# A change to a kernel

A Trainium2 kernel in Tile for eight cores. Each change is traced through the code before it is run; then its result is given, and at the end why.

## The inputs

From the reference program:

~~~python
kernel_name = 'mk_decoder_preln_d1_seqx_r4_b7de1d'
~~~

The reference program's inputs, by name, type and shape, before any split over the cores:

~~~text
x: bfloat16 [2, 512, 1024]
ctx_4096: bfloat16 [2, 1024, 1024]
L0_attn_W_in: bfloat16 [4096, 1024]
L0_attn_conv_w: bfloat16 [2048, 4]
L0_attn_conv_b: bfloat16 [2048]
L0_attn_Wx: bfloat16 [96, 2048]
L0_attn_dt_ln_w: bfloat16 [64]
L0_attn_b_ln_w: bfloat16 [16]
L0_attn_c_ln_w: bfloat16 [16]
L0_attn_Wdt: bfloat16 [2048, 64]
L0_attn_dt_bias: bfloat16 [2048]
L0_attn_A: bfloat16 [2048, 16]
L0_attn_D_param: bfloat16 [2048]
L0_attn_W_out: bfloat16 [1024, 2048]
L0_xattn_x1_scale: bfloat16 [1]
L0_xattn_x1_zp: bfloat16 [1]
L0_xattn_x2_scale: bfloat16 [1]
L0_xattn_x2_zp: bfloat16 [1]
L0_ffn_w_gate: bfloat16 [2752, 1024]
L0_ffn_w_up: bfloat16 [2752, 1024]
L0_ffn_w_down: bfloat16 [1024, 2752]
~~~

## The kernel

This version passes the check below. Parts that the changes do not touch are left out, as marked.

~~~python
from contextlib import ExitStack
import concourse.bass as bass
import concourse.tile as tile
from concourse import mybir
BF = mybir.dt.bfloat16
F16 = mybir.dt.float16
F32 = mybir.dt.float32
U8 = mybir.dt.uint8
ALU = mybir.AluOpType
ACT = mybir.ActivationFunctionType
AX = mybir.AxisListType
ALL = [list(range(8))]
# ... lines 13 to 31 left out
def kernel(tc: tile.TileContext, ins: dict, outs: list) -> None:
    nc = tc.nc
    V, S, G, T = nc.vector, nc.scalar, nc.gpsimd, nc.tensor
    out = outs[0]
    pid = nc.partition_id()
    q = pid % 4
    b4 = (pid // 4) * 4
    es = ExitStack()
    P = es.enter_context(tc.sbuf_pool(name="P", bufs=1))
# ... lines 41 to 45 left out
    psT = es.enter_context(tc.psum_pool(name="psT", bufs=2))
    def bank():
        return psA.tile([128, 512], F32, name="bank")
    def ybank():
        return psY.tile([128, 512], F32, name="ybank")
    def tbank(dt=BF):
        return psT.tile([128, 1024], dt, name="tbank")
    def bcast(stream, dst, src, pattern="R p f -> S p R f", kind="repeat"):
        with tc.collective(replica_groups=ALL, shared_outs=[dst], sems=1, stream=stream) as cc:
            inc = cc.remote_dma_broadcast_einops(dst, src, remote_sem=cc.sems[0], **{kind: pattern})
            cc.wait_inc(cc.sems[0], inc, acquire=[dst])
    ident = P.tile([128, 128], BF, name="ident")
    ident16 = P.tile([128, 128], F16, name="ident16")
    ones = P.tile([128, 128], BF, name="ones")
    mhalf = P.tile([128, 8], F32, name="mhalf")
    nmagic = P.tile([128, 1], F32, name="nmagic")
    qs_b = P.tile([128, 4], BF, name="qs_b")
    qs = P.tile([128, 4], F32, name="qs")
    qinv = P.tile([128, 4], F32, name="qinv")
    nzp = P.tile([128, 2], F32, name="nzp")
    s12 = P.tile([128, 1], F32, name="s12")
    s11 = P.tile([128, 1], F32, name="s11")
    A_sb = P.tile([128, 4, 16], F32, name="A_sb")
    vecs = P.tile([128, 12], F32, name="vecs")
    diagD = P.tile([128, 4, 128], BF, name="diagD")
    wdtT = P.tile([64, 4, 128], BF, name="wdtT")
    dtT = P.tile([64, 512], BF, name="dtT")
    bcn = P.tile([128, 4, 32], BF, name="bcn")
    CT = P.tile([16, 512], BF, name="CT")
    u = P.tile([128, 4, 512], BF, name="u")
# ... lines 76 to 83 stand in the diff
    for y in ys:
        V.memset(y[:], 0.0)
    V.memset(nmagic[:], -MAGIC)
    G.affine_select(out=ident[:], in_=ones[:], compare_op=ALU.is_equal, fill=0.0, base=0,
                    pattern=[[-1, 128]], channel_multiplier=1)
    S.preload_act_table_set("silu_and_others")
# ... lines 90 to 120 stand in the diff
    def load_ctx(k):
        nc.sync.dma_start(out=craw[k][:], in_=ctx[0, k * 128:(k + 1) * 128, :])
    def load_gu(raw, nm):
        nc.sync.dma_start(out=raw[:, 0:2, :], in_=ins[nm][0:256, :].rearrange("(i p) k -> p i k", p=128))
        nc.sync.dma_start(out=raw[0:88, 2, :], in_=ins[nm][256:344, :])
    cw_b = R.tile([128, 4, 4], BF, name="cw_b")
    vec_b = R.tile([12, 128], BF, name="vec_b")
    wx_b = R.tile([96, 512], BF, name="wx_b")
    wdt_b = R.tile([128, 4, 64], BF, name="wdt_b")
# ... lines 130 to 138 stand in the diff
    nc.gpsimd.dma_start(out=vec_b[4:8, :], in_=ins["L0_attn_dt_bias"].ap().rearrange("(c p) -> c p", p=128))
    nc.gpsimd.dma_start(out=vec_b[8:12, :], in_=ins["L0_attn_D_param"].ap().rearrange("(c p) -> c p", p=128))
    for i, nm in enumerate(("x1_scale", "x1_zp", "x2_scale", "x2_zp")):
        nc.sync.dma_start(out=qs_b[:, i:i + 1], in_=ins["L0_xattn_" + nm][:].partition_broadcast(128))
# ... lines 143 to 163 stand in the diff
            V.tensor_scalar(ve[:], mv[:, 1:2], 1e-5, None, op0=ALU.add)
        else:
            V.tensor_scalar(ve[:], mv[:, 1:2], 1e-5, s2, op0=ALU.add, op1=ALU.mult)
        rs = pool.tile([128, 1], F32, name="rs" + tag)
        G.tensor_tensor(rs[:], ve[:], mhalf[:, 0:1], op=ALU.pow)
        return rs
# ... lines 170 to 192 stand in the diff
            pin[c] = bank()
        for k in range(8):
            T.matmul(pin[c][:, hf * 256:(hf + 1) * 256], wT[c][:, k, :], xT[:, k, hf * 256:(hf + 1) * 256],
                     start=(k == 0), stop=(k == 7))
    def evac_up(c):
# ... lines 198 to 263 stand in the diff
    def scale_fin(am, n, w, tag):
        if n > 1:
            V.tensor_reduce(am[0:w, n:n + 1], am[0:w, 0:n], axis=AX.X, op=ALU.max)
        a = am[0:w, n:n + 1] if n > 1 else am[0:w, 0:1]
        sw = RW.tile([128, 1], F32, name="sw" + tag)
        V.tensor_scalar(sw[0:w, :], a, 1.0 / 127.0, 1e-8, op0=ALU.mult, op1=ALU.max)
        iw = RW.tile([128, 1], F32, name="iw" + tag)
        V.reciprocal(iw[0:w, :], sw[0:w, :])
# ... lines 272 to 360 stand in the diff
    gate_silu(1, pg1)
    ms = R2.tile([128, 12], F32, name="ms")
    V.tensor_reduce(ms[:, 0:4], sq[:, :, 0:64], axis=AX.X, op=ALU.add)
    V.tensor_scalar(ms[:, 0:4], ms[:, 0:4], 1.0 / 64, 1e-6, op0=ALU.mult, op1=ALU.add)
    rss = R2.tile([128, 12], F32, name="rss")
    G.tensor_tensor(rss[:, 0:4], ms[:, 0:4], mhalf[:, 0:4], op=ALU.pow)
    V.tensor_reduce(ms[:, 4:12].rearrange("p (j h) -> p j h", j=4),
# ... lines 368 to 406 stand in the diff
                    bcw[:].rearrange("p (h n) -> p h n", h=2).unsqueeze(1).to_broadcast([128, 4, 2, 16]), op=ALU.mult)
    V.tensor_tensor(bcn[:], pss3[:, :, 64:96], sc[:].rearrange("p j h n -> p j (h n)"), op=ALU.mult)
    ptc = tbank()
    for j in range(4):
        T.transpose(ptc[0:16, j * 128:(j + 1) * 128], bcn[:, j, 16:32], ident[:])
    for n0, n1 in ((1, 2), (2, 4), (4, 8), (8, 12), (12, 16)):
        for j in range(4):
            G.affine_select(out=dB[:, j, n0:n1, :],
# ... lines 415 to 432 stand in the diff
            T.matmul(py[c][:], diagD[:, c, :], u[:, c, :], start=True, stop=False)
        pb = bank()
        for j in range(4):
# ... lines 436 to 508 stand in the diff
        O = O_es.enter_context(tc.sbuf_pool(name="O", bufs=1, side="right", reuse_waits="tile"))
# ... lines 510 to 520 stand in the diff
            po.append(bank())
        for hf in range(2):
            T.matmul(po[hf][:], ident[:], xo[:, hf * 512:(hf + 1) * 512], start=True, stop=False)
    def out_proj(c):
        for hf in range(2):
            for s in range(4):
                m = T.matmul(po[hf][:].rearrange("p (r o) -> p r o", r=4),
# ... lines 528 to 590 stand in the diff
            nk = min(8, nblk - k0)
            pt = tbank(dt)
            for k in range(nk):
                T.transpose(pt[:, k * 128:(k + 1) * 128], src[:, (k0 + k) * 128:(k0 + k + 1) * 128], idt[:])
# ... lines 595 to 600 stand in the diff
        V.bn_stats(st[:, hf, :], po[hf][:])
    mv = Q.tile([128, 2], F32, name="mv2")
    V.bn_aggr(mv[:], st[:])
    rs = pow_rs(mv, Q, "2", s11[:])
    nb2 = Q.tile([128, 2], F32, name="nb2")
    V.tensor_scalar(nb2[:, 1:2], mv[:, 0:1], -1.0, None, op0=ALU.mult)
    V.tensor_scalar(nb2[:, 0:1], nb2[:, 1:2], rs[:], qs[:, 1:2], op0=ALU.mult, op1=ALU.add)
    xq8 = Q.tile([128, 1024], U8, name="xq8")
    xq = Q.tile([128, 1024], BF, name="xq", tag="xi")
    V.tensor_scalar(xq8[:, 0:512], po[0][:], rs[:], nb2[:, 0:1], op0=ALU.mult, op1=ALU.add)
    S.activation(xq8[:, 512:1024], po[1][:], ACT.Identity, bias=nb2[:, 0:1], scale=rs[:])
    V.tensor_scalar(xq[:, 0:512], xq8[:, 0:512], qs[:, 1:2], None, op0=ALU.subtract)
    S.activation(xq[:, 512:1024], xq8[:, 512:1024], ACT.Identity, bias=nzp[:, 0:1])
    for hf in range(2):
        S.copy(x1[:, hf * 512:(hf + 1) * 512], po[hf][:])
    xqT = Q.tile([128, 1024], BF, name="xqT", tag="xT")
    def evac_plain(dst):
        def f(eng, o, src, w):
            (V.tensor_copy if eng is V else S.copy)(dst[:, o:o + w], src)
        return f
    def evac_magic(dst):
        def f(eng, o, src, w):
            if eng is V:
                V.tensor_scalar(dst[:, o:o + w], src, MAGIC, None, op0=ALU.subtract)
            else:
                S.activation(dst[:, o:o + w], src, ACT.Identity, bias=nmagic[:])
        return f
    transpose_rows(xq, 8, BF, ident, evac_plain(xqT))
    xx = Q.tile([128, 1032], F32, name="x2")
    halves = (xx[:, 0:512], xx[:, 516:1028])
    mm = Q.tile([128, 4], F32, name="mm")
    st = Q.tile([128, 2, 6], F32, name="st3")
    for hf in range(2):
        ps = bank()
        for k in range(8):
            m = T.matmul(ps[:], xqT[:, k * 128:(k + 1) * 128], ctxq[:, k, hf * 512:(hf + 1) * 512], start=(k == 0), stop=(k == 7))
        xh = halves[hf]
        V.scalar_tensor_tensor(xh, ps[:], s12[:], x1[:, hf * 512:(hf + 1) * 512], op0=ALU.mult, op1=ALU.add)
        V.bn_stats(st[:, hf, :], xh)
# ... lines 640 to 647 stand in the diff
    c3 = Q.tile([128, 4], F32, name="c3")
    V.tensor_reduce(mm[:, 0:1], xx[:, 516:1029], axis=AX.X, op=ALU.max)
    V.tensor_reduce(mm[:, 1:2], xx[:, 515:1028], axis=AX.X, op=ALU.min)
# ... lines 651 to 660 stand in the diff
        ix = Q.tile([128, 1], F32, name="ix" + tag)
        V.reciprocal(ix[:], sx[:])
        return sx, ix
    V.tensor_tensor(mm[:, 2:3], mv[:, 0:1], mm[:, 1:2], op=ALU.subtract)
    V.scalar_tensor_tensor(mm[:, 3:4], mm[:, 0:1], mv[:, 0:1], mm[:, 2:3], op0=ALU.subtract, op1=ALU.max)
    sx = Q.tile([128, 1], F32, name="sx3")
    V.tensor_scalar(sx[:], mm[:, 3:4], c3[:, 1:2], 1e-8, op0=ALU.mult, op1=ALU.max)
    ix = Q.tile([128, 1], F32, name="ix3")
    V.reciprocal(ix[:], sx[:])
    a3 = Q.tile([128, 2], F32, name="a3")
    V.tensor_tensor(a3[:, 0:1], rs[:], ix[:], op=ALU.mult)
    V.tensor_scalar(a3[:, 1:2], c3[:, 0:1], a3[:, 0:1], MAGIC, op0=ALU.mult, op1=ALU.add)
    x16 = Q.tile([128, 1024], F16, name="x16")
    V.tensor_scalar(x16[:, 0:512], halves[0], a3[:, 0:1], a3[:, 1:2], op0=ALU.mult, op1=ALU.add)
# ... lines 675 to 681 stand in the diff
        pg = bank()
        for k in range(8):
            T.matmul(pg[:, 0:344], xiT[:, k * 128:(k + 1) * 128], wg[:, r, k * 344:(k + 1) * 344], start=(k == 0), stop=(k == 7))
        sgm = Q.tile([128, 344], F32, name="sgm", bufs=2)
        S.activation(sgm[:], pg[:, 0:344], ACT.Silu, scale=sx[:])
        for a, b in (((0, 256), (256, 344)) if r == 7 else ((0, 344),)):
            pu = bank()
            for k in range(8):
                m = T.matmul(pu[:, a:b], xiT[:, k * 128:(k + 1) * 128], wu[:, r, k * 344 + a:k * 344 + b],
                             start=(k == 0), stop=(k == 7))
            hv = h[:, r * 344 + a:r * 344 + b]
# ... lines 693 to 709 stand in the diff
    with tc.collective(replica_groups=ALL, shared_outs=[og[:, f, :, :] for f in range(4)], sems=4, stream="out") as cc:
        for f in range(4):
            ps = bank()
            for k in range(22):
                T.matmul(ps[:, 0:256].rearrange("p (r o) -> p r o", r=2), hT[:, k * 128:(k + 1) * 128],
                         wd[:, 2 * f:2 * f + 2, k * 128:(k + 1) * 128], start=(k == 0), stop=(k == 21))
            cs = slice(f * 256, (f + 1) * 256)
            V.scalar_tensor_tensor(o[:, cs], ps[:, 0:256], sh[:], halves[f // 2][:, f % 2 * 256:f % 2 * 256 + 256],
                                   op0=ALU.mult, op1=ALU.add)
            inc = cc.remote_dma_broadcast_einops(og[:, f, :, :], o[:, cs], remote_sem=cc.sems[f], repeat="R p f -> S p R f")
            cc.wait_inc(cc.sems[f], inc, acquire=[og[:, f, :, :]])
            (nc.sync if f % 2 else nc.scalar).dma_start(out=of[:, :, cs], in_=og[:, f, :, :])
    es.close()
~~~

## The check

Each version is built for the chip and then run in the instruction-level simulator with its race detector on. The run must end, and the outputs must be finite and agree with the reference within bounds. A version can fail by a data race, a semaphore race, a deadlock, NaN or inf, wrong values, a read of memory that it has not written, or a refusal by the build. The simulator fills memory that was never written with NaN and refuses most reads of bytes that still belong to an earlier tile. Tile gives a tile its slot at its first write; tiles of one tag take their slots in the order in which the code first writes them, while other ready work may be reordered; a deadlock over slots is found when the kernel is built.

## Change 1, to the kernel above

~~~diff
--- before.py
+++ after.py
@@ -76,8 +76,10 @@
     gate = P.tile([128, 4, 512], BF, name="gate")
     xo = P.tile([128, 1024], BF, name="xo")
     yrecv = [P.tile([128, 8, 128], BF, name=f"yrecv{c}") for c in range(4)]
-    wg = P.tile([128, 8, 8 * 344], BF, name="wg")
     ys = [P.tile([128, 2, 512], BF, name=f"ys{i}") for i in range(2)]
+    snds = {}
+    def new_snd(tag):
+        snds[tag] = P.tile([128, 2816], BF, name="snd_" + tag, tag="snd", bufs=2)
     ctxq = XP.tile([128, 8, 1024], BF, name="ctxq")
     V.memset(ones[:], 1.0)
     V.memset(mhalf[:], -0.5)
@@ -90,31 +92,33 @@
     PE_E, ACT_E, DVE_E, POOL_E, SP_E = (mybir.EngineType.PE, mybir.EngineType.Activation, mybir.EngineType.DVE,
                                         mybir.EngineType.Pool, mybir.EngineType.SP)
     def keep_warm(n):
-        ps = ybank()
+        ps = bank()
         for _ in range(n):
             m = T.matmul(ps[:].rearrange("p (a t) -> p a t", a=4), ones[:], ones[:].unsqueeze(1).to_broadcast([128, 4, 128]), start=True, stop=True)
         return m
     RW_es, P2_es = ExitStack(), ExitStack()
-    RW = RW_es.enter_context(tc.sbuf_pool(name="RW", bufs=1))
+    RW = RW_es.enter_context(tc.sbuf_pool(name="RW", bufs=1, side="right"))
+    raw_g = RW.tile([128, 3, 1024], BF, name="raw_g", tag="gd", bufs=1)
     raw_u = RW.tile([128, 3, 1024], BF, name="raw_u")
-    raw_d = RW.tile([128, 2752], BF, name="raw_d")
     R2 = P2_es.enter_context(tc.sbuf_pool(name="PRE2", bufs=1, side="right"))
     xT = R2.tile([128, 8, 512], BF, name="xT")
     wTg = R2.tile([128, 4, 8, 128], BF, name="wTg")
     raw_o = R2.tile([128, 2048], BF, name="raw_o")
+    craw67 = [R2.tile([128, 1024], BF, name=f"craw{k}") for k in (6, 7)]
     R = PRE_es.enter_context(tc.sbuf_pool(name="PRE", bufs=1))
     x_sb = R.tile([128, 4, 1024], BF, name="x_sb")
-    xns = [R.tile([128, 1024], BF, name=f"xn{i}") for i in range(2)]
-    dconv = R.tile([128, 2, 4, 128], BF, name="dconv")
+    xns = [R.tile([128, 1024], BF, name=f"xn{i}") for i in range(4)]
+    dconv = R.tile([128, 3, 4, 128], BF, name="dconv")
     up = [R.tile([128, 516], BF, name=f"up{c}") for c in range(4)]
-    wi = [R.tile([128, 1024], BF, name=f"wi{c}", tag="wi", bufs=4) for c in range(8)]
+    wi = [R.tile([128, 1024], BF, name=f"wi{c}") for c in range(8)]
     wT = [R.tile([128, 8, 128], BF, name=f"wT{c}") for c in range(4)]
-    raw_g = R.tile([128, 3, 1024], BF, name="raw_g")
-    craw = [R.tile([128, 1024], BF, name=f"craw{k}", tag="craw", bufs=4) for k in range(8)]
-    acc = [R.tile([128, 512], F32, name=f"acc{c}") for c in range(2)]
+    craw = [R.tile([128, 1024], BF, name=f"craw{k}") for k in range(6)] + craw67
+    acc = R.tile([128, 512], F32, name="acc")
     ms_all = tc.manual_schedule(engines={PE_E, ACT_E, DVE_E, POOL_E, SP_E})
     ms_all.__enter__()
     x, W_in, ctx = ins["x"], ins["L0_attn_W_in"], ins["ctx_4096"]
+    def load_x(j):
+        nc.sync.dma_start(out=x_sb[:, j, :], in_=x[0, j * 128:(j + 1) * 128, :])
     def load_wi(c):
         row = (c // 4) * 2048 + (c % 4) * 128
         nc.sync.dma_start(out=wi[c][:], in_=W_in[bass.ds(q * 512 + row, 128), :])
@@ -130,9 +134,11 @@
     A_b = R.tile([128, 4, 16], BF, name="A_b")
     bcw_b = R.tile([128, 32], BF, name="bcw_b")
     dtw_b = R.tile([64, 1], BF, name="dtw_b")
-    for j in range(4):
-        nc.sync.dma_start(out=x_sb[:, j, :], in_=x[0, j * 128:(j + 1) * 128, :])
-    for c in range(4):
+    for j in range(3):
+        load_x(j)
+    load_wi(0)
+    load_x(3)
+    for c in range(1, 4):
         load_wi(c)
     nc.gpsimd.dma_start(out=cw_b[:], in_=ins["L0_attn_conv_w"].ap().rearrange("(c p) k -> p c k", p=128))
     nc.gpsimd.dma_start(out=vec_b[0:4, :], in_=ins["L0_attn_conv_b"].ap().rearrange("(c p) -> c p", p=128))
@@ -143,21 +149,19 @@
     nc.sync.dma_start(out=wx_b[:], in_=ins["L0_attn_Wx"][:, :])
     load_ctx(0)
     load_gu(raw_g, "L0_ffn_w_gate")
-    for k in range(1, 4):
-        load_ctx(k)
+    load_ctx(1)
+    load_ctx(2)
+    load_gu(raw_u, "L0_ffn_w_up")
     for c in range(4, 8):
         load_wi(c)
+    load_ctx(3)
     load_ctx(4)
-    load_ctx(5)
     nc.sync.dma_start(out=wdt_b[:], in_=ins["L0_attn_Wdt"].ap().rearrange("(c p) r -> p c r", p=128))
     nc.sync.dma_start(out=dtw_b[:], in_=ins["L0_attn_dt_ln_w"].ap().rearrange("(r o) -> r o", o=1))
     nc.sync.dma_start(out=bcw_b[:, 0:16], in_=ins["L0_attn_b_ln_w"][:].partition_broadcast(128))
     nc.sync.dma_start(out=bcw_b[:, 16:32], in_=ins["L0_attn_c_ln_w"][:].partition_broadcast(128))
-    load_gu(raw_u, "L0_ffn_w_up")
     nc.sync.dma_start(out=A_b[:], in_=ins["L0_attn_A"].ap().rearrange("(c p) n -> p c n", p=128))
-    nc.sync.dma_start(out=raw_d[:], in_=ins["L0_ffn_w_down"][:, :])
-    load_ctx(6)
-    load_ctx(7)
+    load_ctx(5)
     def pow_rs(mv, pool, tag, s2=None):
         ve = pool.tile([128, 1], F32, name="ve" + tag)
         if s2 is None:
@@ -170,23 +174,28 @@
     lst = [R.tile([128, 2, 6], F32, name=f"stx{j}") for j in range(4)]
     lmv = [R.tile([128, 2], F32, name=f"mvx{j}") for j in range(4)]
     lrs = [None] * 4
+    a1 = R.tile([128, 4], F32, name="a1")
     def bn(j, i):
         V.bn_stats(lst[j][:, i, :], x_sb[:, j, i * 512:(i + 1) * 512])
     def fin(j):
         V.bn_aggr(lmv[j][:], lst[j][:])
         lrs[j] = pow_rs(lmv[j], R, f"x{j}")
+    def norm_x(j):
+        if j == 1:
+            V.tensor_scalar(xns[j][:], x_sb[:, j, :], a1[:, 1:2], lrs[j][:], op0=ALU.add, op1=ALU.mult)
+        else:
+            V.tensor_scalar(xns[j][:], x_sb[:, j, :], lmv[j][:, 0:1], lrs[j][:], op0=ALU.subtract, op1=ALU.mult)
     def t_x(j, eng):
-        V.tensor_scalar(xns[j % 2][:], x_sb[:, j, :], lmv[j][:, 0:1], lrs[j][:], op0=ALU.subtract, op1=ALU.mult)
         pt = psY.tile([128, 1024], BF, name="ybank")
         for k in range(8):
-            T.transpose(pt[:, k * 128:(k + 1) * 128], xns[j % 2][:, k * 128:(k + 1) * 128], ident[:])
+            T.transpose(pt[:, k * 128:(k + 1) * 128], xns[j][:, k * 128:(k + 1) * 128], ident[:])
         return lambda: eng(xT[:, :, j * 128:(j + 1) * 128], pt[:].rearrange("p (k t) -> p k t", k=8))
     def t_wi(c, eng):
         pt = tbank()
         for k in range(8):
             T.transpose(pt[:, k * 128:(k + 1) * 128], wi[c][:, k * 128:(k + 1) * 128], ident[:])
         dst = wT[c][:] if c < 4 else wTg[:, c - 4, :, :]
-        eng(dst.rearrange("p k t -> p (k t)"), pt[:])
+        return lambda: eng(dst.rearrange("p k t -> p (k t)"), pt[:])
     pin = {}
     def inproj(c, hf):
         if hf == 0:
@@ -198,66 +207,76 @@
         S.copy(up[c][:, 4:516], pin[c][:])
     for c in range(4):
         V.memset(up[c][:, 0:4], 0.0)
-    keep_warm(12)
+    keep_warm(14)
+    S.activation(xns[1][:], x_sb[:, 1, :], ACT.Copy, accum_out=a1[:, 0:1])
     bn(0, 0)
     bn(0, 1)
     fin(0)
-    bn(1, 0)
+    V.tensor_scalar(a1[:, 1:2], a1[:, 0:1], -1.0 / 1024, None, op0=ALU.mult)
+    S.activation(xns[1][:], x_sb[:, 1, :], ACT.Square, bias=a1[:, 1:2], accum_out=a1[:, 2:3])
+    bn(2, 0)
+    norm_x(0)
+    bn(2, 1)
+    V.tensor_scalar(a1[:, 3:4], a1[:, 2:3], 1.0 / 1024, 1e-5, op0=ALU.mult, op1=ALU.add)
+    lrs[1] = R.tile([128, 1], F32, name="rsx1")
+    G.tensor_tensor(lrs[1][:], a1[:, 3:4], mhalf[:, 0:1], op=ALU.pow)
+    fin(2)
+    bn(3, 0)
+    norm_x(1)
+    t_wi(0, S.copy)()
+    keep_warm(2)
     t_x(0, S.copy)()
-    t_wi(0, S.copy)
-    bn(1, 1)
-    fin(1)
-    bn(2, 0)
-    ev1 = t_x(1, V.tensor_copy)
-    bn(2, 1)
-    fin(2)
-    ev1()
-    t_wi(1, S.copy)
-    bn(3, 0)
-    inproj(0, 0)
-    t_wi(2, S.copy)
-    inproj(1, 0)
-    ev2 = t_x(2, V.tensor_copy)
+    keep_warm(1)
+    ew1 = t_wi(1, S.copy)
+    keep_warm(1)
+    t_x(1, S.copy)()
+    ew1()
+    norm_x(2)
     bn(3, 1)
     fin(3)
-    ev2()
+    t_wi(2, S.copy)()
+    ex2 = t_x(2, V.tensor_copy)
+    G.affine_select(out=dconv[:], in_=cw_b[:, 1:4, :].unsqueeze(3).to_broadcast([128, 3, 4, 128]),
+                    compare_op=ALU.is_equal, fill=0.0, base=0, pattern=[[0, 3], [0, 4], [-1, 128]], channel_multiplier=1)
+    ex2()
+    norm_x(3)
+    V.tensor_copy(qs[:], qs_b[:])
+    V.reciprocal(qinv[:], qs[:])
+    V.tensor_scalar(nzp[:, 0:1], qs[:, 1:2], -1.0, None, op0=ALU.mult)
+    V.tensor_scalar(nzp[:, 1:2], qs[:, 3:4], -1.0, None, op0=ALU.mult)
+    inproj(0, 0)
+    ew3 = t_wi(3, V.tensor_copy)
+    ex3 = t_x(3, V.tensor_copy)
+    ew3()
+    ex3()
+    inproj(1, 0)
+    wxT = R.tile([128, 4, 96], BF, name="wxT")
+    pt = tbank()
+    T.transpose(pt[:, 0:12], vec_b[:], ident[0:12, 0:12])
+    for c in range(4):
+        T.transpose(pt[:, 128 + c * 96:128 + (c + 1) * 96], wx_b[:, c * 128:(c + 1) * 128], ident[0:96, 0:96])
+    V.tensor_copy(vecs[:], pt[:, 0:12])
+    S.copy(wxT[:].rearrange("p c t -> p (c t)"), pt[:, 128:512])
     inproj(2, 0)
-    t_wi(3, S.copy)
-    cw = R.tile([128, 4, 4], F32, name="cw")
-    V.tensor_copy(cw[:], cw_b[:])
-    t_x(3, V.tensor_copy)()
     inproj(3, 0)
+    cw = R.tile([128, 4], F32, name="cw")
+    V.tensor_copy(cw[:], cw_b[:, 0, :])
+    V.tensor_mul(s12[:], qs[:, 0:1], qs[:, 2:3])
+    V.tensor_mul(s11[:], qs[:, 0:1], qs[:, 0:1])
     inproj(0, 1)
     evac_up(0)
     inproj(1, 1)
     evac_up(1)
-    for c in (2, 3):
-        G.affine_select(out=dconv[:, c - 2, :, :], in_=cw_b[:, c, :].unsqueeze(2).to_broadcast([128, 4, 128]),
-                        compare_op=ALU.is_equal, fill=0.0, base=0, pattern=[[0, 4], [-1, 128]], channel_multiplier=1)
-    pt = tbank()
-    T.transpose(pt[:, 0:12], vec_b[:], ident[0:12, 0:12])
-    V.tensor_copy(vecs[:], pt[:, 0:12])
-    V.tensor_copy(qs[:], qs_b[:])
-    V.reciprocal(qinv[:], qs[:])
-    V.tensor_mul(s12[:], qs[:, 0:1], qs[:, 2:3])
-    V.tensor_mul(s11[:], qs[:, 0:1], qs[:, 0:1])
-    V.tensor_scalar(nzp[:, 0:1], qs[:, 1:2], -1.0, None, op0=ALU.mult)
-    V.tensor_scalar(nzp[:, 1:2], qs[:, 3:4], -1.0, None, op0=ALU.mult)
     def ctx_quant(k):
         q8 = R.tile([128, 1024], U8, name="q8c", bufs=2)
         G.tensor_scalar(q8[:], craw[k][:], qinv[:, 2:3], qs[:, 3:4], op0=ALU.mult, op1=ALU.add)
         G.tensor_scalar(ctxq[:, k, :], q8[:], 1.0, nzp[:, 1:2], op0=ALU.mult, op1=ALU.add)
-    def conv_v(c):
-        V.tensor_scalar(acc[c][:], up[c][:, 1:513], cw[:, c, 0:1], None, op0=ALU.mult)
-        for k in range(1, 4):
-            V.scalar_tensor_tensor(acc[c][:], up[c][:, 1 + k:513 + k], cw[:, c, k:k + 1], acc[c][:],
-                                   op0=ALU.mult, op1=ALU.add)
     def silu_u(c, src):
         S.activation(u[:, c, :], src, ACT.Silu, bias=vecs[:, c:c + 1])
     def conv_pe(c):
         pc = ybank()
         for k in range(4):
-            T.matmul(pc[:], dconv[:, c - 2, k, :], up[c][:, 1 + k:513 + k], start=(k == 0), stop=(k == 3))
+            T.matmul(pc[:], dconv[:, c - 1, k, :], up[c][:, 1 + k:513 + k], start=(k == 0), stop=(k == 3))
         return pc
     def absmax(am, i, p, w):
         V.tensor_reduce(am[0:w, i:i + 1], p, axis=AX.X, op=ALU.max, apply_absolute_value=True)
@@ -272,89 +291,81 @@
         return sw, iw
     GU = ((0, 128), (128, 128), (256, 88))
     DCH = ((0, 1024), (1024, 2048), (2048, 2752))
-    DAM = ((0, 552), (552, 1104), (1104, 1656), (1656, 2208), (2208, 2752))
     am_g = [RW.tile([128, 1], F32, name=f"amg{i}") for i in range(3)]
     am_u = [RW.tile([128, 1], F32, name=f"amu{i}") for i in range(3)]
     am_d = RW.tile([128, 8], F32, name="amd")
-    for i, (r0, w) in enumerate(GU[:2]):
-        absmax(am_g[i], 0, raw_g[0:w, i, :], w)
-    G.affine_select(out=diagD[:], in_=vecs[:, 8:12].unsqueeze(2).to_broadcast([128, 4, 128]),
-                    compare_op=ALU.is_equal, fill=0.0, base=0, pattern=[[0, 4], [-1, 128]], channel_multiplier=1)
-    conv_v(0)
-    wxT = R.tile([128, 4, 96], BF, name="wxT")
-    pt = tbank()
-    for c in range(4):
-        T.transpose(pt[:, c * 96:(c + 1) * 96], wx_b[:, c * 128:(c + 1) * 128], ident[0:96, 0:96])
-    S.copy(wxT[:].rearrange("p c t -> p (c t)"), pt[:, 0:384])
-    inproj(2, 1)
-    evac_up(2)
-    conv_v(1)
-    inproj(3, 1)
-    evac_up(3)
-    silu_u(0, acc[0][:])
-    pc2 = conv_pe(2)
-    silu_u(2, pc2[:])
-    pc3 = conv_pe(3)
-    silu_u(3, pc3[:])
-    silu_u(1, acc[1][:])
-    absmax(am_g[2], 0, raw_g[0:88, 2, :], 88)
-    pw = bank()
-    for j in range(4):
-        for i, c in enumerate((0, 2, 3, 1)):
-            T.matmul(pw[:, j * 96:(j + 1) * 96], u[:, c, j * 128:(j + 1) * 128], wxT[:, c, :],
-                     start=(i == 0), stop=(i == 3))
-    part = R.tile([128, 384], BF, name="part")
-    V.tensor_copy(part[:], pw[:, 0:384])
-    for k in range(3):
-        ctx_quant(k)
-    recv = R.tile([128, 8, 384], BF, name="recv")
-    bcast("ssm", recv[:], part[:])
-    nc.sync.dma_start(out=raw_o[:], in_=ins["L0_attn_W_out"][:, :])
-    nc.sync.dma_start(out=xo[:], in_=x[0, bass.ds(q * 128, 128), :])
-    for k in range(3, 5):
-        ctx_quant(k)
-    for c in range(4, 8):
-        t_wi(c, S.copy)
-    def gate_mm(c):
-        ps = psT.tile([128, 512], F32, name="tbank")
-        for k in range(8):
-            T.matmul(ps[:], wTg[:, c, k, :], xT[:, k, :], start=(k == 0), stop=(k == 7))
-        return ps
-    def gate_silu(c, ps):
-        return S.activation(gate[:, c, :], ps[:], ACT.Silu)
-    def trans_gu(raw, tag):
-        snd = P.tile([128, 2816], BF, name="snd_" + tag, tag="snd", bufs=2)
-        sv = snd[:, 0:2752].rearrange("p (k o) -> p k o", k=8)
-        for i, (r0, w) in enumerate(GU):
-            pt = tbank()
-            for k in range(8):
-                T.transpose(pt[:, k * 128:k * 128 + w], raw[0:w, i, k * 128:(k + 1) * 128], ident[0:w, 0:w])
-            S.copy(sv[:, :, r0:r0 + w], pt[:].rearrange("p (k o) -> p k o", k=8)[:, :, 0:w])
-        return snd
-    gate_silu(0, gate_mm(0))
-    for i, (r0, w) in enumerate(GU):
+    scales = {}
+    def absmax_gu(raw, am, i):
+        absmax(am[i], 0, raw[0:GU[i][1], i, :], GU[i][1])
+    def quant_g(i):
+        r0, w = GU[i]
         sw, iw = scale_fin(am_g[i], 1, w, f"g{i}")
         t16 = R.tile([128, 1024], F16, name="t16", bufs=2)
         V.tensor_scalar(t16[0:w, :], raw_g[0:w, i, :], iw[0:w, :], MAGIC, op0=ALU.mult, op1=ALU.add)
         V.tensor_scalar(raw_g[0:w, i, :], t16[0:w, :], MAGIC, sw[0:w, :], op0=ALU.subtract, op1=ALU.mult)
-    sg = trans_gu(raw_g, "g")
-    bcw = R2.tile([128, 32], F32, name="bcw")
-    V.tensor_copy(bcw[:], bcw_b[:])
+    for i in range(3):
+        absmax_gu(raw_g, am_g, i)
+    ctx_quant(0)
+    G.affine_select(out=diagD[:], in_=vecs[:, 8:12].unsqueeze(2).to_broadcast([128, 4, 128]),
+                    compare_op=ALU.is_equal, fill=0.0, base=0, pattern=[[0, 4], [-1, 128]], channel_multiplier=1)
+    for k in range(1, 4):
+        ctx_quant(k)
+    V.tensor_scalar(acc[:], up[0][:, 1:513], cw[:, 0:1], None, op0=ALU.mult)
+    for k in range(1, 4):
+        V.scalar_tensor_tensor(acc[:], up[0][:, 1 + k:513 + k], cw[:, k:k + 1], acc[:], op0=ALU.mult, op1=ALU.add)
+    inproj(2, 1)
+    evac_up(2)
+    pc1 = conv_pe(1)
+    inproj(3, 1)
+    silu_u(1, pc1[:])
+    evac_up(3)
+    pc2 = conv_pe(2)
+    pc3 = conv_pe(3)
+    silu_u(0, acc[:])
+    silu_u(2, pc2[:])
+    silu_u(3, pc3[:])
+    absmax_gu(raw_u, am_u, 0)
+    eg = t_wi(4, S.copy)
+    pw = bank()
+    for i, c in enumerate((1, 0, 2, 3)):
+        for j in range(4):
+            T.matmul(pw[:, j * 96:(j + 1) * 96], u[:, c, j * 128:(j + 1) * 128], wxT[:, c, :],
+                     start=(i == 0 and j == 0), stop=(i == 3 and j == 3))
+    eg()
+    part = R.tile([128, 384], BF, name="part")
+    V.tensor_copy(part[:], pw[:, 0:384])
+    recv = R.tile([128, 8, 384], BF, name="recv")
+    bcast("ssm", recv[:], part[:])
+    ctx_quant(4)
+    ctx_quant(5)
+    for c in range(5, 8):
+        t_wi(c, S.copy)()
+    def gate_mm(c, ps, k0=0, k1=8):
+        for k in range(k0, k1):
+            T.matmul(ps[:], wTg[:, c, k, :], xT[:, k, :], start=(k == 0), stop=(k == 7))
+    def gate_silu(c, ps):
+        return S.activation(gate[:, c, :], ps[:], ACT.Silu)
+    pg0, pg1 = bank(), bank()
+    gate_mm(0, pg0)
+    gate_silu(0, pg0)
+    for i in range(3):
+        quant_g(i)
     pt = tbank()
     for c in range(4):
         T.transpose(pt[0:64, c * 128:(c + 1) * 128], wdt_b[:, c, :], ident[:])
+    bcw = R2.tile([128, 32], F32, name="bcw")
+    V.tensor_copy(bcw[:], bcw_b[:])
     dtw = R.tile([64, 1], F32, name="dtw")
     V.tensor_copy(dtw[:], dtw_b[:])
     V.tensor_scalar(wdtT[:].rearrange("p c t -> p (c t)"), pt[0:64, 0:512], dtw[:], None, op0=ALU.mult)
     V.tensor_copy(A_sb[:], A_b[:])
     V.tensor_copy(ident16[:], ident[:])
-    for i, (r0, w) in enumerate(GU[:2]):
-        absmax(am_u[i], 0, raw_u[0:w, i, :], w)
+    gate_mm(1, pg1, 0, 5)
     pss = bank()
     for r in range(4):
         T.matmul(pss[:, 0:384], ident[:], recv[:, bass.ds(b4 + r, 1), :].rearrange("p a t -> p (a t)"),
                  start=(r == 0), stop=(r == 3))
-    pg1 = gate_mm(1)
+    gate_mm(1, pg1, 5, 8)
     pss3 = pss[:, 0:384].rearrange("p (j f) -> p j f", j=4)
     sq = R2.tile([128, 4, 96], F32, name="sq")
     S.activation(sq[:].rearrange("p j f -> p (j f)"), pss[:, 0:384], ACT.Square)
@@ -368,39 +379,39 @@
                     sq[:, :, 64:96].rearrange("p j (h n) -> p j h n", h=2), axis=AX.X, op=ALU.add)
     V.tensor_scalar(ms[:, 4:12], ms[:, 4:12], 1.0 / 16, 1e-6, op0=ALU.mult, op1=ALU.add)
     G.tensor_tensor(rss[:, 4:12], ms[:, 4:12], mhalf[:], op=ALU.pow)
-    absmax(am_d, 0, raw_d[:, DAM[0][0]:DAM[0][1]], 128)
+    pg2 = bank()
+    gate_mm(2, pg2)
+    gate_silu(2, pg2)
     dtn = R2.tile([128, 4, 64], BF, name="dtn")
     V.tensor_tensor(dtn[:], pss3[:, :, 0:64], rss[:, 0:4].unsqueeze(2).to_broadcast([128, 4, 64]), op=ALU.mult)
     ptd = tbank()
     for j in range(4):
         T.transpose(ptd[0:64, j * 128:(j + 1) * 128], dtn[:, j, :], ident[:])
     V.tensor_copy(dtT[:], ptd[0:64, 0:512])
-    absmax(am_d, 1, raw_d[:, DAM[1][0]:DAM[1][1]], 128)
-    ctx_quant(5)
-    q8r = [R2.tile([128, 1024], U8, name=f"q8r{k}") for k in range(2)]
-    for k in range(6, 8):
-        S.activation(q8r[k - 6][:], craw[k][:], ACT.Identity, bias=qs[:, 3:4], scale=qinv[:, 2:3])
     PRE_es.close()
+    WG = es.enter_context(tc.sbuf_pool(name="WG", bufs=1, reuse_waits="tile"))
     SC = SC_es.enter_context(tc.sbuf_pool(name="SC", bufs=1, reuse_waits="tile"))
     dB = SC.tile([128, 4, 16, 128], BF, name="dB")
     dl = [SC.tile([128, 512], F32, name=f"dl{c}") for c in range(4)]
     duT = [SC.tile([128, 4, 128], BF, name=f"duT{c}") for c in range(4)]
     Cb = SC.tile([128, 16, 512], BF, name="Cb")
-    def delta_mm(c):
-        ps = psT.tile([128, 512], F32, name="tbank")
+    wg = WG.tile([128, 8, 8 * 344], BF, name="wg")
+    def delta_mm(c, ps):
         T.matmul(ps[:], wdtT[:, c, :], dtT[:], start=True, stop=True)
         return ps
     def softplus(c, ps):
         S.activation(dl[c][:], ps[:], ACT.Softplus, bias=vecs[:, 4 + c:5 + c])
-    def make_du(c, eng, ev):
+    def make_du(c, eng):
         du = SC.tile([128, 512], BF, name=f"du{c}", tag="du", bufs=1)
         eng.tensor_tensor(du[:], dl[c][:], u[:, c, :], op=ALU.mult)
+        return du
+    def trans_du(c, du):
         pt = tbank()
         for j in range(4):
             T.transpose(pt[:, j * 128:(j + 1) * 128], du[:, j * 128:(j + 1) * 128], ident[:])
-        return lambda: ev(duT[c][:].rearrange("p j d -> p (j d)"), pt[:, 0:512])
+        return duT[c][:].rearrange("p j d -> p (j d)"), pt[:, 0:512]
     S.preload_act_table_set("softplus")
-    softplus(0, delta_mm(0))
+    softplus(0, delta_mm(0, psT.tile([128, 512], F32, name="tbank")))
     S.preload_act_table_set("exp_and_others")
     sc = R2.tile([128, 4, 2, 16], F32, name="sc")
     V.tensor_tensor(sc[:], rss[:, 4:12].rearrange("p (j h) -> p j h", j=4).unsqueeze(3).to_broadcast([128, 4, 2, 16]),
@@ -415,18 +426,22 @@
                             in_=bcn[:, j, n0:n1].unsqueeze(2).to_broadcast([128, n1 - n0, 128]),
                             compare_op=ALU.is_equal, fill=0.0, base=0,
                             pattern=[[0, n1 - n0], [-1, 128]], channel_multiplier=1)
-    ev = make_du(0, V, V.tensor_copy)
     for j in range(4):
         V.tensor_scalar(dB[:, j, 0, :], ident[:], bcn[:, j, 0:1], None, op0=ALU.mult)
-    ev()
     V.tensor_copy(CT[:], ptc[0:16, 0:512])
+    du = make_du(0, V)
+    V.tensor_copy(*trans_du(0, du))
     cdram = DR.tile([16, 512], BF, name="cdram")
     nc.sync.dma_start(out=cdram[:], in_=CT[:])
     for n0 in range(0, 16, 4):
         nc.sync.dma_start(out=Cb[:, n0:n0 + 4, :], in_=cdram[n0:n0 + 4, :].partition_broadcast(128))
+    nc.sync.dma_start(out=raw_o[:], in_=ins["L0_attn_W_out"][:, :])
+    load_ctx(6)
+    load_ctx(7)
+    nc.sync.dma_start(out=xo[:], in_=x[0, bass.ds(q * 128, 128), :])
     ms_all.__exit__(None, None, None)
     py = [None] * 4
-    hs, exps, pool_mult = {}, {}, {}
+    hs, hcs, exps, pool_mult = {}, {}, {}, {}
     def step(c, n):
         if n == 0:
             py[c] = ybank()
@@ -436,73 +451,89 @@
             T.matmul(pb[:, j * 128:(j + 1) * 128], duT[c][:, j, :], dB[:, j, n, :], start=True, stop=True)
         dA = SC.tile([128, 512], F32, name=f"dA{c}_{n}", tag="dA", bufs=5)
         exps[c, n] = S.activation(dA[:], dl[c][:], ACT.Exp, scale=A_sb[:, c, n:n + 1])
-        h = SC.tile([128, 512], BF, name=f"h{c}_{n}", tag="h", bufs=7)
+        h = SC.tile([128, 512], BF, name=f"h{c}_{n}", tag="h", bufs=6)
         V.tensor_tensor_scan(h[:], dA[:], pb[:], 0.0, op0=ALU.mult, op1=ALU.add)
         hs[c, n] = h
     def times_c(c, n, eng):
         hC = SC.tile([128, 512], BF, name=f"hC{c}_{n}", tag="hC", bufs=3)
         pool_mult[c, n] = eng.tensor_tensor(hC[:], hs[c, n][:], Cb[:, n, :], op=ALU.mult)
-        T.matmul(py[c][:], ident[:], hC[:], start=False, stop=(n == 15))
+        hcs[c, n] = hC
+    def add_y(c, n):
+        T.matmul(py[c][:], ident[:], hcs[c, n][:], start=False, stop=(n == 15))
     def finish_c(c):
         y = ys[c % 2]
-        V.tensor_tensor(y[:, bass.ds(pid // 4, 1), :].rearrange("p a t -> p (a t)"), py[c][:], gate[:, c, :], op=ALU.mult)
+        yv = y[:, bass.ds(pid // 4, 1), :].rearrange("p a t -> p (a t)")
+        if c == 3:
+            V.scalar_tensor_tensor(yv, py[c][:], 0.5, gate[:, c, :], op0=ALU.mult, op1=ALU.mult)
+        else:
+            V.tensor_tensor(yv, py[c][:], gate[:, c, :], op=ALU.mult)
         bcast("y", yrecv[c][:], y[:].rearrange("p a (s t) -> p (a s) t", s=4), "R p S f -> S p R f", "rearrange")
+    def gate3():
+        ps = psT.tile([128, 512], F32, name="tbank")
+        gate_mm(3, ps)
+        th = R2.tile([128, 512], BF, name="th")
+        S.activation(th[:], ps[:], ACT.Tanh, scale=0.5)
+        return lambda: V.scalar_tensor_tensor(gate[:, 3, :], th[:], 1.0, ps[:], op0=ALU.add, op1=ALU.mult)
+    dps = {}
+    def deltas():
+        for c in (1, 2):
+            dps[c] = delta_mm(c, psT.tile([128, 512], F32, name="tbank"))
+        dps[3] = delta_mm(3, ybank())
     def visit():
         S.preload_act_table_set("softplus")
         for c in range(1, 4):
-            softplus(c, delta_mm(c))
-        S.preload_act_table_set("silu_and_others")
-        for c in range(2, 4):
-            gate_silu(c, gate_mm(c))
+            softplus(c, dps[c])
         S.preload_act_table_set("exp_and_others")
-    scales = {}
     q8w = RW.tile([128, 1024], mybir.dt.int8, name="q8w")
+    raw_d = []
     def quant1(raw, w, kk, key):
         S.activation(q8w[0:w, 0:kk], raw, ACT.Copy, scale=scales[key][1][0:w, :])
     def quant2(raw, w, kk, key):
         S.activation(raw, q8w[0:w, 0:kk], ACT.Copy, scale=scales[key][0][0:w, :])
-    wo_snd = P.tile([128, 2816], BF, name="snd_o", tag="snd", bufs=2)
+    def trans_gu(raw, tag, i):
+        if i == 0:
+            new_snd(tag)
+        r0, w = GU[i]
+        pt = tbank()
+        for k in range(8):
+            T.transpose(pt[:, k * 128:k * 128 + w], raw[0:w, i, k * 128:(k + 1) * 128], ident[0:w, 0:w])
+        sv = snds[tag][:, 0:2752].rearrange("p (k o) -> p k o", k=8)
+        return lambda: S.copy(sv[:, :, r0:r0 + w], pt[:].rearrange("p (k o) -> p k o", k=8)[:, :, 0:w])
     def trans_o(k0):
+        if k0 == 0:
+            new_snd("o")
         pt = tbank()
         for k in range(8):
             T.transpose(pt[:, k * 128:(k + 1) * 128], raw_o[:, (k0 + k) * 128:(k0 + k + 1) * 128], ident[:])
-        S.copy(wo_snd[:, k0 * 128:(k0 + 8) * 128], pt[:])
-    def ctx_tail(k):
-        S.activation(ctxq[:, k, :], q8r[k - 6][:], ACT.Identity, bias=nzp[:, 1:2])
-    snds = {}
-    def new_snd(tag):
-        snds[tag] = P.tile([128, 2816], BF, name="snd_" + tag, tag="snd", bufs=2)
-    def trans_u(i):
-        if i == 0:
-            new_snd("u")
-        r0, w = GU[i]
-        pt = tbank()
-        for k in range(8):
-            T.transpose(pt[:, k * 128:k * 128 + w], raw_u[0:w, i, k * 128:(k + 1) * 128], ident[0:w, 0:w])
-        sv = snds["u"][:, 0:2752].rearrange("p (k o) -> p k o", k=8)
-        S.copy(sv[:, :, r0:r0 + w], pt[:].rearrange("p (k o) -> p k o", k=8)[:, :, 0:w])
+        return lambda: S.copy(snds["o"][:, k0 * 128:(k0 + 8) * 128], pt[:])
+    q8r = R2.tile([128, 1024], U8, name="q8r")
+    def ctx_a(k):
+        S.activation(q8r[:], craw[k][:], ACT.Identity, bias=qs[:, 3:4], scale=qinv[:, 2:3])
+    def ctx_b(k):
+        S.activation(ctxq[:, k, :], q8r[:], ACT.Identity, bias=nzp[:, 1:2])
+    def load_d():
+        raw_d.append(RW.tile([128, 3072], BF, name="raw_d", tag="gd", bufs=1))
+        nc.sync.dma_start(out=raw_d[0][:, 0:2752], in_=ins["L0_ffn_w_down"][:, :])
     def trans_d(k0):
         if k0 == 0:
             new_snd("d")
+            G.memset(snds["d"][64:128, 21 * 128:22 * 128], 0.0)
         sd = snds["d"]
         pt = tbank()
         nk = min(8, 22 - k0)
         for k in range(nk):
             w = min(128, 2752 - (k0 + k) * 128)
-            T.transpose(pt[0:w, k * 128:(k + 1) * 128], raw_d[:, (k0 + k) * 128:(k0 + k) * 128 + w], ident[:])
+            T.transpose(pt[0:w, k * 128:(k + 1) * 128], raw_d[0][:, (k0 + k) * 128:(k0 + k) * 128 + w], ident[:])
         if k0 + nk == 22:
             S.copy(sd[:, k0 * 128:21 * 128], pt[:, 0:(nk - 1) * 128])
             S.copy(sd[0:64, 21 * 128:22 * 128], pt[0:64, (nk - 1) * 128:nk * 128])
-            G.memset(sd[64:128, 21 * 128:22 * 128], 0.0)
         else:
             S.copy(sd[:, k0 * 128:(k0 + nk) * 128], pt[:, 0:nk * 128])
-    def dve_scales():
-        for i in range(2, 5):
-            absmax(am_d, i, raw_d[:, DAM[i][0]:DAM[i][1]], 128)
-        absmax(am_u[2], 0, raw_u[0:88, 2, :], 88)
+    def u_scales():
         for i, (r0, w) in enumerate(GU):
+            if i > 0:
+                absmax_gu(raw_u, am_u, i)
             scales["u", i] = scale_fin(am_u[i], 1, w, f"u{i}")
-        scales["d"] = scale_fin(am_d, 5, 128, "d")
     holder = {}
     def open_out():
         P2_es.close()
@@ -510,11 +541,11 @@
         holder["wout"] = O.tile([128, 8, 16, 128], BF, name="wout")
     def send_wout():
         wout_f = holder["wout"][:].rearrange("p r k o -> p r (k o)")
-        with tc.issue_after(pool_mult[2, 1].ins):
-            bcast("wo", wout_f, wo_snd[:, 0:2048])
+        with tc.issue_after(pool_mult[2, 3].ins):
+            bcast("wo", wout_f, snds["o"][:, 0:2048])
     def send_wg():
-        with tc.issue_after(pool_mult[0, 5].ins):
-            bcast("wg", wg[:], sg[:, 0:2752])
+        with tc.issue_after(pool_mult[1, 6].ins):
+            bcast("wg", wg[:], snds["g"][:, 0:2752])
     po = []
     def open_po():
         for hf in range(2):
@@ -528,63 +559,97 @@
                              yrecv[c][:, bass.ds(b4 + s, 1), :].rearrange("p a t -> p (a t)"),
                              holder["wout"][:, 4 * hf:4 * hf + 4, s * 4 + c, :], start=False, stop=(c == 3 and s == 3))
         return m
-    def dus(c):
-        return lambda: make_du(c, G, S.copy)()
-    acts = {
-        (0, 3): [dve_scales],
-        (0, 12): [visit],
-        (0, 14): [dus(1)],
-        (1, 2): [lambda: trans_o(0), lambda: trans_o(8)],
-        (1, 4): [lambda: ctx_tail(6)],
-        (1, 6): [lambda: ctx_tail(7)],
-        (1, 10): [dus(2)],
-        (1, 15): [open_out],
-        (2, 0): [lambda: trans_u(0)],
-        (2, 3): [lambda: trans_u(1)],
-        (2, 5): [lambda: trans_u(2), send_wout],
-        (2, 10): [dus(3)],
-        (3, 0): [open_po],
-        (3, 1): [lambda: trans_d(0), lambda: out_proj(0)],
-        (3, 3): [lambda: trans_d(8)],
-        (3, 5): [lambda: trans_d(16), lambda: out_proj(1)],
-        (3, 10): [lambda: out_proj(2)],
-    }
-    qq = []
-    for i, (r0, w) in enumerate(GU):
-        for f in (quant1, quant2):
-            qq.append(lambda f=f, i=i, w=w: f(raw_u[0:w, i, :], w, 1024, ("u", i)))
-    for a, b in DCH:
-        for f in (quant1, quant2):
-            qq.append(lambda f=f, a=a, b=b: f(raw_d[:, a:b], 128, b - a, "d"))
-    for c, n in ((1, 7), (1, 8), (1, 9), (1, 11), (1, 12), (1, 14), (2, 6), (2, 7), (2, 9), (2, 11), (2, 13), (2, 15)):
-        acts.setdefault((c, n), []).append(qq.pop(0))
-    on_dve = {(0, 11), (0, 15), (1, 5), (1, 13), (2, 7), (3, 2), (3, 8), (3, 14), (3, 15)}
-    with tc.manual_schedule(engines={ACT_E, DVE_E}):
-        for c in range(4):
-            for n in range(16):
+    dus = {}
+    def du_a(c):
+        dus[c] = make_du(c, G)
+    def du_b(c):
+        S.copy(*trans_du(c, dus[c]))
+    later = {}
+    def put(key, f):
+        later[key] = f()
+    def run(key):
+        later.pop(key)()
+    acts = {}
+    def at(c, n, f, *a):
+        acts.setdefault((c, n), []).append(lambda: f(*a))
+    def quant_u(i, f):
+        w = GU[i][1]
+        f(raw_u[0:w, i, :], w, 1024, ("u", i))
+    at(0, 4, put, "g3", gate3)
+    at(0, 6, run, "g3")
+    at(0, 8, u_scales)
+    at(0, 10, deltas)
+    at(0, 13, visit)
+    at(0, 14, du_a, 1)
+    at(0, 15, du_b, 1)
+    for i in range(3):
+        at(1, 2 + i, put, f"g{i}", lambda i=i: trans_gu(raw_g, "g", i))
+        at(1, 3 + i, run, f"g{i}")
+    at(1, 6, load_d)
+    at(1, 7, put, "o0", lambda: trans_o(0))
+    at(1, 8, run, "o0")
+    at(1, 8, put, "o8", lambda: trans_o(8))
+    at(1, 9, run, "o8")
+    at(1, 9, ctx_a, 6)
+    at(1, 11, ctx_b, 6)
+    at(1, 12, ctx_a, 7)
+    at(1, 14, ctx_b, 7)
+    at(1, 10, du_a, 2)
+    at(1, 12, du_b, 2)
+    at(1, 15, open_out)
+    at(2, 4, send_wout)
+    for i in range(3):
+        at(2, 3 + 3 * i, quant_u, i, quant1)
+        at(2, 4 + 3 * i, quant_u, i, quant2)
+        at(2, 5 + 3 * i, put, f"u{i}", lambda i=i: trans_gu(raw_u, "u", i))
+        at(2, 6 + 3 * i, run, f"u{i}")
+    at(2, 12, du_a, 3)
+    at(2, 14, du_b, 3)
+    at(3, 2, open_po)
+    at(3, 3, out_proj, 0)
+    at(3, 5, out_proj, 1)
+    at(3, 11, out_proj, 2)
+    on_dve = {(0, 0), (0, 1), (0, 2), (0, 11), (0, 15), (1, 5), (1, 13), (2, 7), (3, 2), (3, 8), (3, 14), (3, 15)}
+    LAG = 2
+    with tc.manual_schedule(engines={PE_E, ACT_E, DVE_E}):
+        for i in range(64 + LAG):
+            c, n = divmod(i, 16)
+            if i < 64:
                 for f in acts.get((c, n), ()):
                     f()
                 step(c, n)
                 if c == 0 and 6 <= n < 9:
                     times_c(0, n - 6, V)
-                if (c, n) == (0, 9):
-                    send_wg()
                 if not (c == 0 and n < 3):
                     times_c(c, n, V if (c, n) in on_dve else G)
-                if n == 3 and c > 0:
-                    finish_c(c - 1)
+                if (c, n) == (1, 7):
+                    send_wg()
+            if i >= LAG + 6 and i - LAG - 6 < 3:
+                add_y(0, i - LAG - 6)
+            if i >= LAG + 3:
+                add_y(*divmod(i - LAG, 16))
+            if n == 3 and 0 < c < 4:
+                finish_c(c - 1)
         finish_c(3)
-    mo = out_proj(3)
-    with tc.issue_after(exps[3, 15].ins):
+        for i, (a, b) in enumerate(DCH):
+            absmax(am_d, i, raw_d[0][:, a:b], 128)
+        scales["d"] = scale_fin(am_d, 3, 128, "d")
         S.preload_act_table_set("silu_and_others")
-    with tc.issue_after(mo.ins):
+        a, b = DCH[0]
+        quant1(raw_d[0][:, a:b], 128, b - a, "d")
+        q8d = SC.tile([128, 1024], mybir.dt.int8, name="q8d", tag="du", bufs=1)
+        quant2(raw_d[0][:, a:b], 128, b - a, "d")
+        for i in (1, 2):
+            a, b = DCH[i]
+            G.tensor_scalar(q8d[:, 0:b - a], raw_d[0][:, a:b], scales["d"][1][:], 0.0, op0=ALU.mult, op1=ALU.add)
+            G.tensor_scalar(raw_d[0][:, a:b], q8d[:, 0:b - a], scales["d"][0][:], 0.0, op0=ALU.mult, op1=ALU.add)
         keep_warm(9)
-    su, sd = snds["u"], snds["d"]
+        mo = out_proj(3)
+        keep_warm(4)
     SC_es.close()
-    RW_es.close()
     WU = es.enter_context(tc.sbuf_pool(name="WU", bufs=1, reuse_waits="tile"))
     wu = WU.tile([128, 8, 2752], BF, name="wu", offset=0)
-    bcast("wu", wu[:], su[:, 0:2752])
+    bcast("wu", wu[:], snds["u"][:, 0:2752])
     Q = es.enter_context(tc.sbuf_pool(name="Q", bufs=1, reuse_waits="tile"))
     def transpose_rows(src, nblk, dt, idt, evac):
         for k0 in range(0, nblk, 8):
@@ -595,6 +660,8 @@
             m = nk // 2 * 128
             evac(V, k0 * 128, pt[:, 0:m], m)
             evac(S, k0 * 128 + m, pt[:, m:nk * 128], nk * 128 - m)
+    ms_post = tc.manual_schedule(engines={PE_E, ACT_E, DVE_E})
+    ms_post.__enter__()
     x1 = Q.tile([128, 1024], F32, name="x1")
     st = Q.tile([128, 2, 6], F32, name="st2")
     for hf in range(2):
@@ -640,8 +707,9 @@
         if hf == 0:
             V.tensor_reduce(xx[:, 1028:1029], xh, axis=AX.X, op=ALU.max)
             V.tensor_reduce(xx[:, 515:516], xh, axis=AX.X, op=ALU.min)
-    with tc.issue_after(m.ins):
-        keep_warm(15)
+    for k0 in (0, 8, 16):
+        trans_d(k0)
+    keep_warm(10)
     mv = Q.tile([128, 2], F32, name="mv3")
     V.bn_aggr(mv[:], st[:])
     rs = pow_rs(mv, Q, "3")
@@ -651,10 +719,11 @@
     V.tensor_scalar(c3[:, 0:1], mv[:, 0:1], -1.0, None, op0=ALU.mult)
     V.tensor_scalar(c3[:, 1:2], rs[:], 1.0 / 127.0, None, op0=ALU.mult)
     O_es.close()
+    RW_es.close()
     X_es.close()
     O2 = es.enter_context(tc.sbuf_pool(name="O2", bufs=1, side="right", reuse_waits="tile"))
     wd = O2.tile([128, 8, 22 * 128], BF, name="wd")
-    bcast("wd", wd[:], sd[:])
+    bcast("wd", wd[:], snds["d"][:])
     def q_scale(amax, tag):
         sx = Q.tile([128, 1], F32, name="sx" + tag)
         V.tensor_scalar(sx[:], amax, 1.0 / 127.0, 1e-8, op0=ALU.mult, op1=ALU.max)
@@ -675,7 +744,7 @@
     S.activation(x16[:, 512:1024], halves[1], ACT.Identity, bias=a3[:, 1:2], scale=a3[:, 0:1])
     xiT = Q.tile([128, 1024], BF, name="xiT", tag="xT")
     transpose_rows(x16, 8, F16, ident16, evac_magic(xiT))
-    h = Q.tile([128, 2752], BF, name="hh")
+    h = O2.tile([128, 2752], BF, name="hh")
     hm = Q.tile([128, 9], F32, name="hm")
     nh = 0
     for r in range(8):
@@ -693,17 +762,17 @@
             V.scalar_tensor_tensor(hv, pu[:, a:b], sx[:], sgm[:, a:b], op0=ALU.mult, op1=ALU.mult)
             V.tensor_reduce(hm[:, nh:nh + 1], hv, axis=AX.X, op=ALU.max, apply_absolute_value=True)
             nh += 1
-    with tc.issue_after(m.ins):
-        keep_warm(6)
+    keep_warm(6)
     am = Q.tile([128, 1], F32, name="am4")
     V.tensor_reduce(am[:], hm[:], axis=AX.X, op=ALU.max)
     sh, ih = q_scale(am[:], "4")
-    h16 = Q.tile([128, 2816], F16, name="h16")
+    h16 = O2.tile([128, 2816], F16, name="h16")
     G.memset(h16[:, 2752:2816], MAGIC)
     for a, b in DCH:
         V.tensor_scalar(h16[:, a:b], h[:, a:b], ih[:], MAGIC, op0=ALU.mult, op1=ALU.add)
-    hT = Q.tile([128, 22 * 128], BF, name="hT")
+    hT = O2.tile([128, 22 * 128], BF, name="hT")
     transpose_rows(h16, 22, F16, ident16, evac_magic(hT))
+    ms_post.__exit__(None, None, None)
     og = WU.tile([128, 4, 8, 256], BF, name="og", offset=0)
     o = Q.tile([128, 1024], BF, name="o", tag="xi")
     of = out.rearrange("b t d -> (b t) d").rearrange("(r p) d -> p r d", p=128)
~~~

### Trace

1. Diff hunks, in order.
- P: `wg` leaves P; `new_snd` makes tag "snd" tiles, bufs=2.
- `keep_warm` uses `bank()`; RW moves to the right side; `raw_g` takes tag "gd"; `craw67` sits in PRE2; `xns`, `wi`, `craw` get separate buffers; `dconv` has 3 planes; one `acc`.
- Load order on the sync queue changes.
- `a1` statistics on ScalarE; `norm_x`; `t_wi` returns a closure.
- Projections and conv are reordered; `dconv` index becomes c-1; `pw` loops c outside j.
- Gates 0 to 2 use `bank()`, with `pg1` split 0:5 and 5:8.
- `wg` goes to pool WG; `raw_o`, `craw67` and `xo` load late.
- Scan loop: h bufs 7 to 6, `LAG` adds, `gate3` by Tanh, `deltas`, new `acts`, `raw_d` in "gd", `q8d` in tag "du".
- Tail: PE/ACT/DVE order fixed, `trans_d` late, RW closed later, `hh`, `h16`, `hT` in O2.

2. `a1`: is the tile-1 norm right? Copy with `accum_out=a1[:, 0:1]` sums x; the column times -1/1024 is minus the mean; Square with that bias sums (x-mean)²; 1/1024 and 1e-5 follow, then pow -0.5. `norm_x(1)` adds minus the mean and multiplies by `lrs[1]`. The two ACT outputs into `xns[1]` are overwritten by `norm_x(1)` before `t_x(1)` reads it. `lst[1]` and `lmv[1]` lose their readers too. `lrs[2]` and `lrs[3]` are set by `fin` before use.

3. Early PSUM. psT has 2 slots: `ew1` holds one until after `t_x(1)`, which uses "ybank"; `ew3` holds one, then runs. `pin[0..3]` need four bank slots, as before, and `keep_warm` tiles precede them on PE. `pc1`, `pc2`, `pc3` share the ybank slots: even with two, `silu_u(1, pc1[:])` stands before `evac_up(3)` on ACT and needs only `pc1`, so `pc3` gets its slot.

4. `conv_pe(1..3)` uses planes 0..2, filled from `cw_b[:, 1:4, :]`. Channel 0 uses `acc` and `cw[:, 0:1..3:4]`, copied from `cw_b[:, 0, :]`. `wxT` comes from columns 128:512, four blocks of 96: correct.

5. `pw`: does one start serve four column groups? Start is at i=0, j=0 only. The Trainium skill, "PSUM — Partial Sum Buffer", says that first flag clears the bits of the whole bank in the written quadrants, and a later matmul without it overwrites where bits are clear. So j=1..3 overwrite at i=0, and i=1..3 add. M is 128, so all quadrants are covered. `pg1` split around `pss` lies in another bank, so its bits survive.

6. Late loads: `craw67` and `raw_o` are in R2, which closes at (1,15). `ctx_a(7)` is at (1,12), `ctx_b(7)` at (1,14), `trans_o` at (1,7) and (1,8). `q8r` is reused serially on ACT. All eight `ctxq` planes are written: 0..5 by `ctx_quant`, 6 and 7 here.

7. h with bufs=6. Scans 0..5 fill six slots; scan (0,6) needs a seventh tile, while `times_c(0,0,V)` comes after it on the fixed DVE order. Cycle? h(0,3) is read by `times_c(0,3,G)` at i=3, h(0,4) and h(0,5) at i=4 and 5, all on Pool, needing no later DVE work. Slots come from a free pool, so h(0,6) can take the slot of h(0,3), h(0,7) that of h(0,4). A strictly rotating scheme would cycle here; the free pool closes it, leaving residual risk.

8. hC, 3 slots: write order 3,4,5,0,6,1,7,2,8. Adds: i=5 gives 3, i=6 gives 4, i=7 gives 5, i=8 gives 0 and 6, i=9 gives 1 and 7, i=10 gives 2 and 8. `times_c(0,1,V)` at i=7 waits for add 5, which needs hC(0,5) and PE work through pb of step 7; that pb needs an earlier scan. `times_c(0,2,V)` at i=8 waits for add 6, whose multiply is on Pool with a slot freed by add 4. No cycle. At i=17 (0,15) adds with stop, and `finish_c(0)` is at i=19. The last adds are i=64 and 65, before `finish_c(3)`.

9. Mid-loop PSUM: `gate3` holds a tbank from (0,4) to (0,6). `deltas` at (0,10) takes both tbanks and a ybank beside `py[0]`; `visit` at (0,13) frees them before `du_b(1)` at (0,15) and `py[1]` at (1,0). `po` takes two banks at (3,2).

10. Gate 3: (tanh(g/2)+1)·g times 0.5 in `finish_c(3)` is silu(g). The skill lists tanh in `exp_and_others`, "ScalarE: Activation LUTs". Each fused op has one PSUM input.

11. "snd": first writes g (1,3), o (1,8), u (2,6), d in the tail. `send_wg` follows `pool_mult[1, 6]`, after `g2` ran at (1,5); `send_wout` follows `pool_mult[2, 3]`. Neither key is in `on_dve`. "gd": `raw_d` is loaded at (1,6) after the last `raw_g` transposes at (1,4). `trans_d` writes sd[64:128] of block 21 by memset and 0:64 by copy, so all 2816 columns are defined.

12. `raw_d` chunks: ACT quantizes 0:1024, Pool the other two through `q8d`; `scale_fin(am_d, 3, ...)` matches three maxima. `q8d` is 1024 bytes, like du, and follows du3.

13. Space per partition, in bytes. P 39488, WG 44032, SC 65536: left 149056. Right: ctxq 16384 (if alone in its pool), RW 13984, PRE2 29440: 59808. Sum 208864 against about 212,800. With O: 63136 right, left 149056 until SC closes, sum 212192; then left 127552 plus Q near 18900, sum about 209600. Later O2 is 61824. All fit, though the pool lines 41 to 45 are left out.

14. Pool nesting: left PRE closes before WG and SC; SC closes before WU and Q. Right: R2 closes before O; O, RW, X close in that order, after `trans_d`. `reuse_waits="tile"` covers WG, WU and O2.

15. Nothing above fails. The riskiest new access is the write of h(0,6) with six slots, closed by the Pool reads that free h(0,3) to h(0,5); space is second. The forecast is a pass.

Verdict before the run: it passes the check (chance of passing: 77 in 100).

### Result

The version passed the check.

## Why change 1 passed

A near version read memory that it had not written, or went out of bounds:

~~~text
concourse.bass_interp.WorkerFailure: Worker process crashed during simulation: 1 (exit code 1), 2 (exit code 1), 3 (exit code 1), 4 (exit code 1), 5 (exit code 1), 6 (exit code 1), 7 (exit code 1), 8 (exit code 1)
Worker 1 raised RuntimeError: Attempt to read data for sbuf tensor ctxq_145 (id: 33) accessed memory that's uninitialized
(The other workers' errors are in this exception's `raised`, and on stderr.)
~~~

From that version to this one:

~~~diff
--- before.py
+++ after.py
@@ -337,6 +337,6 @@
     recv = R.tile([128, 8, 384], BF, name="recv")
     bcast("ssm", recv[:], part[:])
-    gatem = R.tile([1, 8], F32, name="gatem")
     ctx_quant(4)
+    ctx_quant(5)
     for c in range(5, 8):
         t_wi(c, S.copy)()
~~~

The easiest place to break is the coverage of `ctxq`. The tail matmul reads `ctxq[:, k, hf * 512:(hf + 1) * 512]` for k from 0 to 7, so each of the eight planes needs its own writer. The change removes the `ctx_quant(5)` that stood after the `dtT` copy and keeps the ScalarE part at planes 6 and 7, now through `ctx_a` and `ctx_b`.

The count holds: `ctx_quant(0)`, the loop `for k in range(1, 4)`, then `ctx_quant(4)` and `ctx_quant(5)` write planes 0 to 5. `at(1, 11, ctx_b, 6)` and `at(1, 14, ctx_b, 7)` write the last two, from `craw67`, which lies in PRE2 and so outlives `PRE_es.close()`.

The near version lacks exactly `ctx_quant(5)`, and its run stops with a read of `ctxq_145` that is uninitialized. Its only other difference is the tile `gatem`. The message names no plane, but the diff leaves plane 5 as the one without a writer. The rule, that a version can fail by a read of memory that it has not written, comes from the check, and the message shows it for `ctxq`.

The six `h` slots hold as well: `times_c(0, n, G)` for n = 3 to 5 lets Pool free slots while DVE still holds back `times_c(0, 0, V)`.

On a chip. No chip run of this version is shown, and a pass in the simulator leaves that open.

The trace in hindsight. The forecast was right. Step 6 decided it: "All eight `ctxq` planes are written: 0..5 by `ctx_quant`, 6 and 7 here" is the coverage the near version lacked. The sums of step 13 recount to 149056, 59808 and 208864 bytes, with the pool lines 41 to 45 left out. The pass settles the doubt of step 7, that six `h` slots might rotate into a cycle, and the doubt of step 13 over space. Step 15 ranked the write of h(0,6) as riskiest; the near run shows `ctxq` plane 5 was at least as close to failing. Step 3 allowed for two ybank slots, a number in left-out lines.

To carry over. When a change moves per-plane work between places and engines, list the writer of every plane that the later loop reads; here one call decides whether plane 5 of `ctxq` is ever written.
